# A change to a kernel

A Trainium2 kernel in raw Bass. Each change is traced through the code before it is run; then its result is given, and at the end why.

## The inputs

From the reference program:

~~~python
kernel_name = 'mk_macaron_d1_jaxref_r8_05fe4f'
~~~

The reference program's inputs, by name, type and shape:

~~~text
L0_attn_x: float32 [8, 512, 128]
L0_attn_Wq: float32 [128, 128]
L0_attn_Wk: float32 [128, 64]
L0_attn_Wv: float32 [128, 64]
L0_attn_Wo: float32 [128, 128]
L0_attn_head_scales: float32 [8]
L0_attn_head_dirs: float32 [8, 3]
L0_ffn_gate_w: float32 [16, 128]
L0_ffn_w1: float32 [16, 128, 512]
L0_ffn_w2: float32 [16, 512, 128]
~~~

## The kernel

This version passes the check below. Parts that the changes do not touch are left out, as marked.

~~~python
from contextlib import ExitStack
import numpy as np
import concourse.bass as bass
from concourse import mybir
F32 = mybir.dt.float32
BF16 = mybir.dt.bfloat16
I32 = mybir.dt.int32
ALU = mybir.AluOpType
ACT = mybir.ActivationFunctionType
X = mybir.AxisListType.X
P = 128
B, T, D = 8, 512, 128
TOKENS = B * T
TILES = TOKENS // P
TB = T // P
H, KV, HD = 8, 4, 16
G = H // KV
SINKS = 4
E, FF = 16, 512
CAP = 320
PAIRS = E // 2
HALF = P // 2
PC = 2 * CAP // P
EARLY = 3
FC = FF // P
ROW = D + 4
MEAN, RSTD, WEIGHT, TOKEN = D, D + 1, D + 2, D + 3
NOWHERE = 8000.0
EPS = 1e-5
SCALE = 0.25
MASKED = -1e30
PAYS = 4
RG = P // KV
HEADS = H + KV
SINK_FROM = 2
ST = TB - SINK_FROM
def constants():
# ... lines 38 to 40 left out
    def add(name, a):
        a = np.ascontiguousarray(a, np.float32).reshape(P, -1)
        tabs[name] = a
        cols[name] = a.shape[1]
# ... lines 45 to 54 left out
    row = np.arange(P)[:, None]
    sink_of = np.where(p % RG < SINKS, p % RG, -1)
    own_kv = (row // RG == np.arange(KV)[None, :]) & (row % RG < SINKS)
    add("own_kv", np.broadcast_to(own_kv[:, :, None], (P, KV, 2 * HD)))
    add("repeat", sink_of[None, :] == row)
    add("sink_rows", np.repeat((row // RG == np.arange(KV)[None, :]) & (row % RG < HD), SINKS, 1))
    add("sink_rows1", np.repeat((row // RG == np.arange(KV)[None, :]) & (row % RG <= HD), SINKS, 1))
    tabs16, cols16 = {}, {}
    def addh(name, a):
        tabs16[name] = np.ascontiguousarray(a, np.float32).reshape(P, -1)
        cols16[name] = tabs16[name].shape[1]
    addh("identb", np.eye(P))
    prev = np.where(p[None, :] > q[:, None], 0.0, MASKED)
    own = np.where(p[None, :] <= q[:, None], 0.0, MASKED)
    addh("window", np.concatenate([prev, own], 1))
    addh("turned_window", np.concatenate([prev.T, own.T], 1))
    prev_sinks = np.where(p[None, :] < SINKS, 0.0, prev)
    addh("window1", np.concatenate([prev_sinks, own], 1))
    addh("turned_window1", np.concatenate([prev_sinks.T, own.T], 1))
    addh("rolled_window", np.roll(np.concatenate([prev.T, own.T], 1), HALF, 0))
    addh("rolled_window1", np.roll(np.concatenate([prev_sinks.T, own.T], 1), HALF, 0))
    addh("upto", p[:, None] <= p[None, :])
    addh("ones", np.ones((P, P)))
    at, ath, o = {}, {}, 0
    for k, c in cols.items():
        at[k] = (o, o + c)
        o += c
    o = 0
    for k, c in cols16.items():
        ath[k] = (o, o + c)
        o += c
    bf16 = mybir.dt.np(BF16)
    return np.concatenate(list(tabs.values()), 1), at, np.concatenate(list(tabs16.values()), 1).astype(bf16), ath
class Count:
    def __init__(self, sem):
        self.sem, self.base, self.local, self.turn = sem, 0, 0, None
    def enter(self, turn, per):
        self.base, self.local, self.turn, self.per = self.value(), 0, turn, per
    def leave(self, turns):
        assert self.local == self.per, (self.sem, self.local, self.per)
        self.base, self.local, self.turn = self.base + turns * self.per, 0, None
    def value(self):
        at = self.base + self.local
        return at if self.turn is None else self.turn * self.per + at
    def up(self):
        self.local += 1
        return self.value()
class Bank:
    def __init__(self):
        self.last = None
    def take(self, eng, i, sem, reads, wait=lambda eng, s, value: eng.wait_ge(s, value)):
        if self.last is not None:
            s, value, at = self.last
            v = value(at if isinstance(at, int) == isinstance(i, int) else i - 1)
            if not isinstance(v, int) or v > 0:
                wait(eng, s, v)
        self.last = (sem, reads, i)
    def drain(self, eng, i):
        s, value, at = self.last
        eng.wait_ge(s, value(at if isinstance(at, int) else i - 1))
def macaron(nc, x, Wq, Wk, Wv, Wo, head_scales, head_dirs, gate_w, w1, w2, out):
    cf, at, ch, ath = constants()
# ... lines 117 to 119 left out
    slots_d = [nc.dram_tensor(f"slots{i}", (E * CAP, ROW), F32, kind="Internal").ap() for i in range(2)]
    x1_d = nc.dram_tensor("x1", (TOKENS, D), F32, kind="Internal").ap()
# ... lines 122 to 129 left out
    with ctx:
        def sb(name, shape, dt=F32):
            return ctx.enter_context(nc.sbuf_tensor(name, shape, dt))
        def sem(name):
            return ctx.enter_context(nc.semaphore(name))
# ... lines 135 to 137 left out
        tab16 = {k: cht[:, a:b] for k, (a, b) in ath.items()}
# ... lines 139 to 185 left out
        amv = sb("amv", [P, TB, 2])
        aveps = sb("aveps", [P, TB])
        arstd = sb("arstd", [P, TB])
        anbias = sb("anbias", [P, TB])
        an = sb("an", [P, TB, D])
        anT = sb("anT", [P, TB, P])
        qkv = sb("qkv", [P, TB, H + KV, HD])
        vall = sb("vall", [P, TILES, KV, HD])
        vaug = sb("vaug", [P, TB, KV, 2 * HD])
        roped = sb("roped", [P, TB, HEADS, HD])
        qk = [sb(f"qk{i}", [P, TB, HEADS, RG]) for i in range(3)]
        rtmp = sb("rtmp", [P, TB, H + KV, HD])
        dprod = sb("dprod", [P, TB, H, 3])
        dsum = sb("dsum", [P, TB, H])
        dscaled = sb("dscaled", [P, TB, H])
        qkT = sb("qkT", [P, TB, 3 * P])
        qnT = [sb(f"qnT{i}", [P, G, P]) for i in range(2)]
        ksink = sb("ksink", [P, KV * SINKS])
        mx = sb("mx", [P, H])
        junk = sb("junk", [P, H, 2 * P], BF16)
        nsink = sb("nsink", [P, H])
        ksinkb = sb("ksinkb", [P, KV, RG])
        psT = [sb(f"psT{i}", [P, G * P]) for i in range(2)]
        vsink = [sb(f"vsink{i}", [P, P]) for i in range(2)]
        probs = [sb(f"probs{i}", [P, KV, G, 2, P]) for i in range(2)]
        ou = sb("ou", [P, G, P])
        rden = sb("rden", [P, G, KV])
        on = sb("on", [P, D])
        oT = sb("oT", [P, P])
        sc = [ctx.enter_context(nc.psum_tensor(f"sc{i}", [P, 2, 512], F32)) for i in range(2)]
        b4, b5, b6, b7 = (ctx.enter_context(nc.psum_tensor(f"b{i}", [P, 512], F32)) for i in (4, 5, 6, 7))
        hid = [sc[0][:, 0, 0:CAP], sc[0][:, 1, 0:CAP], sc[1][:, 0, 0:CAP], sc[1][:, 1, 0:CAP]]
        yps = [b6[:, 0:CAP], b7[:, 0:CAP]]
        b7r, b7s, b7v = b7[:, D:2 * D], b7[:, 2 * D:2 * D + H * SINKS], b7[:, 3 * D:4 * D]
# ... lines 220 to 277 left out
        qk_copied = sem("qk_copied")
# ... lines 279 to 298 left out
        N_WEIGHTS = 8
        def wait(eng, s, value):
            if not isinstance(value, int) or value > 0:
                eng.wait_ge(s, value)
        def wait_apart(eng, s, value):
            if isinstance(value, int):
                return wait(eng, s, value)
            value = eng.to_reg(value)
            eng.wait_ge(tables_in, 48)
            eng.wait_ge(s, value)
        def has(i, n):
            return not isinstance(i, int) or 0 <= i < n
        def sweep(eng, step, start, lo, hi, stop, counts=()):
            for i in range(start, lo):
                step(i)
            with eng.Fori(lo, hi) as i:
                for c, per in counts:
                    c.enter(i - lo, per)
                step(i)
            for c, per in counts:
                c.leave(hi - lo)
            for i in range(hi, stop):
                step(i)
        def sweep2(eng, step, start, lo, hi, stop, counts=()):
            for i in range(start, lo):
                step(i, i // 2, i % 2)
            with eng.Fori(lo // 2, hi // 2) as j:
                for c, per in counts:
                    c.enter(j - lo // 2, per)
                for u in range(2):
                    step(j * 2 + u, j, u)
            for c, per in counts:
                c.leave((hi - lo) // 2)
            for i in range(hi, stop):
                step(i, i // 2, i % 2)
        E_LO, E_HI = 1, PAIRS - 1
        E2_LO, E2_HI = 2, PAIRS - 2
        HALVES = (range(0, TB // 2), range(TB // 2, TB))
        LAST = 2 * B - 1
        def scattered_of(b):
            return scattered[b % PAYS], 16 * TB * ((B + b) // PAYS)
        def tiles(n, k):
            return xall[:, bass.ds(n, k), :]
        def rotate(v, link, u, bb, turn=lambda: None):
            half, h = HD // 2, HEADS
            two = slice(2 * u, 2 * u + 2)
            v.memset(qk[bb % 3][:, two, 0:H, HD:HD + 1], 0.0)
            v.tensor_tensor(roped[:, two], qkv[:, two], cos4[:, two].unsqueeze(2).to_broadcast([P, 2, h, HD]), ALU.mult)
            v.tensor_tensor(rtmp[:, two, :, 0:half], qkv[:, two, :, half:], sin4[:, two, 0:half].unsqueeze(2).to_broadcast([P, 2, h, half]), ALU.mult)
            link(v.tensor_tensor(rtmp[:, two, :, half:], qkv[:, two, :, 0:half], sin4[:, two, half:].unsqueeze(2).to_broadcast([P, 2, h, half]), ALU.mult))
            turn()
            v.tensor_tensor(qk[bb % 3][:, two, :, 0:HD], roped[:, two], rtmp[:, two], ALU.add).then_inc(a_roped, 1)
        def sink_tile(b, t):
            return b * ST + t - SINK_FROM
        block = ctx.enter_context(nc.Block())
        @block.sync
        def _(sp):
            def load(b):
                wait(sp, x_in[b % 2], 16 * (b // 2))
                sp.dma_start(xall[:, TB * b:TB * (b + 1), :], x_b[b]).then_inc(x_in[b % 2], 16)
# ... lines 359 to 378 left out
            for g in range(G):
                sp.dma_start(dirs[:, KV * g:KV * (g + 1), :],
                             head_dirs.rearrange("(j g) c -> g j c", g=G)[g].unsqueeze(0).to_broadcast([P, KV, 3])).then_inc(weights_in, 16)
            sp.dma_start(hs[:, :], head_scales.unsqueeze(0).to_broadcast([P, H])).then_inc(weights_in, 16)
            sp.dma_start(x1_d, x_rows).then_inc(x_copied, 16)
            def experts(phase):
# ... lines 385 to 428 left out
        def _(pe):
            mm, turn = nc.tensor.matmul, nc.tensor.transpose
            bank4, bank5, bank6, bank7 = Bank(), Bank(), Bank(), Bank()
            def warm(n, into=sc[1][:, 1, :]):
                for _ in range(n):
                    mm(into, identb, cht[:, 0:512], start=True, stop=True)
# ... lines 435 to 437 left out
            def beside(eng, s, value):
                pass
            def r_turn(g, i, g_of, bank, ps, normed, ts=range(TB)):
                bank.take(pe, i, r_xnT, lambda i: g_of(i) + 1)
                for t in ts:
                    pe.wait_ge(r_xn, normed + (t + 1))
                    last = turn(ps[:, P * t:P * (t + 1)], xn[:, t, :], ident)
                last.then_inc(r_turned, 1)
            def r_logit(g, i, g_of, bank, ps, ts=range(TB), free=lambda eng, s, value: eng.wait_ge(s, value)):
                pe.wait_ge(r_xnT, g + 1)
                bank.take(pe, i, r_diff, lambda i: g_of(i) + 1, free)
                for t in ts:
                    last = mm(ps[:, E * t:E * (t + 1)], xnT[:, t, :], gwT[:, :], start=(t == ts[0]), stop=(t == ts[-1]), skip_group_check=True)
                last.then_inc(r_logits, 1)
            def r_ranks(g, i, g_of, bank, ps, ts=range(TB)):
                n = len(ts)
                pe.wait_ge(r_onehot, g + 1)
                if bank is not None:
                    bank.take(pe, i, r_based, lambda i: g_of(i) + 1)
                mm(ps[:, 0:n * E], tab16["upto"], onehot[:, ts[0]:ts[0] + n].rearrange("p t e -> p (t e)"), start=True, stop=False, skip_group_check=True)
                for t in range(n):
                    last = mm(ps[:, E * (t + 1):E * (n + 1)].rearrange("p (t e) -> p t e", e=E), tab16["ones"],
                              onehot[:, ts[0] + t:ts[0] + t + 1, :].to_broadcast([P, n - t, E]), start=False, stop=(t == n - 1), skip_group_check=True)
                last.then_inc(r_rank, 1)
            def route_step(k):
                if has(k + 1, B):
                    r_turn(k + 1, k, lambda i: i + 1, bank4, b4, (k + 1) * TB)
                if has(k, B):
                    r_ranks(k, k, lambda i: i, bank7, b7r)
                if has(k + 1, B):
                    r_logit(k + 1, k, lambda i: i + 1, bank5, b5)
            for k in range(-1, B):
                route_step(k)
            def experts(phase):
                g0 = PAIRS * phase
                def turn_in(p):
                    g = p + g0
                    wait(pe, e_rows, (max(g - 2, g0) if isinstance(p, int) else g - 2) * PC)
                    n = EARLY if isinstance(p, int) and p == 0 else 4
                    for c in range(PC):
                        pe.wait_ge(e_xn, g * PC + (c + 1))
                        last = turn(b4[:, P * c:P * (c + 1)] if c < n else b5[:, P * (c - n):P * (c - n + 1)], en[:, c, :], ident)
                        if n == EARLY and c == n - 1:
                            last.then_inc(e_early, 1)
                    last.then_inc(e_turned, 1)
                def up(p, a):
                    g = p + g0
                    pe.wait_ge(w1_in[a], (g + 1) * 16)
                    if a == 0:
                        pe.wait_ge(e_xT, g + 1)
                        if isinstance(p, int) and p == 0:
                            pe.wait_ge(e_early_xT, phase + 1)
                    for f in range(FC):
                        wait(pe, e_gelu, (g * 2 + a - 1) * FC + f + 1)
                        mm(hid[f], w1s[a][:, P * f:P * (f + 1)], enT[:, :, HALF * a:HALF * (a + 1)],
                           start=True, stop=True).then_inc(e_hid, 1)
                def down(p, a):
                    g = p + g0
                    pe.wait_ge(w2_in[a], (g + 1) * 16)
                    wait(pe, e_yT[a], g)
                    for f in range(FC):
                        pe.wait_ge(e_gelu, (g * 2 + a) * FC + f + 1)
                        last = mm(yps[a], w2s[a][:, f, :], hT[a][:, f, :], start=(f == 0), stop=(f == FC - 1))
                    last.then_inc(e_yps[a], 1)
                def turn_back(p):
                    g = p + g0
                    for a in range(2):
                        pe.wait_ge(e_yT[a], g + 1)
                    if has(p + 2, PAIRS):
                        pe.wait_ge(e_xT, g + 3)
                    else:
                        pe.wait_ge(e_rows, g * PC)
                    for c in range(PC):
                        last = turn(b4[:, P * c:P * (c + 1)] if c < 4 else b5[:, 0:P], yT[:, c, :], ident)
                    last.then_inc(e_back, 1)
                def step(p):
# ... lines 514 to 525 left out
                    if has(p, PAIRS):
                        down(p, 0)
                    if has(p - 1, PAIRS) and not (isinstance(p, int) and p == PAIRS - 1):
                        turn_back(p - 1)
                pe.wait_ge(scattered[PAYS - 1], 16 * TB * (B // PAYS) * (1 + phase))
                warm(8)
                sweep(pe, step, -1, E_LO, E_HI, PAIRS + 1)
            bank4.drain(pe, 0)
            bank5.drain(pe, 0)
            bank6.drain(pe, 0)
            bank7.drain(pe, 0)
            experts(0)
            pe.wait_ge(e_gelu, 2 * PAIRS * FC)
            pe.wait_ge(e_rows, PAIRS * PC)
            for a in range(2):
                pe.wait_ge(e_yT[a], PAIRS)
            pe.wait_ge(weights_in, 16 * N_WEIGHTS)
            pe.wait_ge(weights_scaled, 1)
            warm(40)
            def a_turn(bb, b):
                bank6.take(pe, b, a_xnT, lambda b: b + 4)
                for t in range(TB):
                    pe.wait_ge(a_xn, bb * TB + (t + 1))
                    last = turn(b6[:, P * t:P * (t + 1)], an[:, t, :], ident)
                last.then_inc(a_turned, 1)
            def a_project(bb, b, half):
                pe.wait_ge(a_xnT, bb + 1)
                bank6.take(pe, b, a_qkv_copied, lambda b: (b + 2) * 2 + half + 1)
                for u in range(2):
                    last = mm(b6[:, 2 * D * u:2 * D * (u + 1)], anT[:, 2 * half + u, :], wqkv[:, :],
                              start=(u == 0), stop=(u == 1), skip_group_check=True)
                last.then_inc(a_qkv, 1)
            def turn_qk(n, t, bb, b, d):
                pe.wait_ge(a_bent, bb * 2 + t // 2 + 1)
                bank4.take(pe, b, qk_copied, lambda b: b * TB + d + 1)
                for i in range(3):
                    last = turn(b4[:, P * i:P * (i + 1)], qk[bb % 3][:, t, KV * i:KV * (i + 1), :].rearrange("p h c -> p (h c)"), ident)
                last.then_inc(qk_turned, 1)
            def turn_qn(n, t, b):
                pe.wait_ge(nm_ready, n + 1)
                bank6.take(pe, b, qn_copied, lambda b: b * TB + t + 1)
                for g in range(G):
                    last = turn(b6[:, P * g:P * (g + 1)], qk[b % 3][:, t, KV * g:KV * (g + 1), :].rearrange("p h c -> p (h c)"), ident)
                last.then_inc(qn_turned, 1)
            def masks(n, t, h, maxed):
                wait(pe, s_maxed, maxed)
                for jj in range(2):
                    bank = sc[h][:, jj, :].rearrange("p (g k) -> p g k", g=G)
                    table = tab16[("rolled_window" if jj else "turned_window") + ("1" if t == 1 else "")]
                    for c in range(KV):
                        lo, hi = RG * c if t else P, P + RG * (c + 1)
                        at = (RG * c + HALF * jj) % P
                        mm(bank[RG * c:RG * (c + 1), :, lo:hi], identb[at:at + RG, at:at + RG],
                           table[at:at + RG, lo:hi].unsqueeze(1).to_broadcast([RG, G, hi - lo]),
                           start=True, stop=False, skip_group_check=True)
            def score(t, j, g):
                lo = 0 if t else P
                rows_j = slice(RG * j, RG * (j + 1))
                bank = sc[j // 2][:, j % 2, :].rearrange("p (g k) -> p g k", g=G)
                return mm(bank[:, g, lo:2 * P], qkT[rows_j, t, P * g:P * (g + 1)],
                          qkT[rows_j, t - 1:t + 1, G * P:] if t else qkT[rows_j, t, G * P:],
                          start=(g == 0), stop=(g == G - 1), skip_group_check=True)
            def turned_score(t, j, kb):
                rows_j = slice(RG * j, RG * (j + 1))
                bank = sc[j // 2][:, j % 2, :].rearrange("p (g b q) -> p g b q", b=2, g=G)
                return mm(bank[:, :, kb], qkT[rows_j, t - 1 + kb, G * P:], qnT[t % 2][rows_j], start=False, stop=(kb == 1), skip_group_check=True)
            def both_scores(c, tc, k, t, h):
                fresh_half, old_half = has(c, TILES), has(k, TILES)
                if old_half:
                    pe.wait_ge(qn_copied, k + 1)
                    masks(k, t, 1 - h, c * 2 + h if fresh_half else c * 2)
                if fresh_half:
                    pe.wait_ge(qk_copied, c + 1)
                    if c == 1:
                        pe.wait_ge(s_maxed, 1 + h)
                    wait(pe, st_exp, c * 2 - 3 + h)
                for i in range(2):
                    for jj in range(2):
                        if fresh_half:
                            last_s = score(tc, 2 * h + jj, i)
                            if i and jj:
                                last_s.then_inc(s_ready, 1)
                    for jj in range(2):
                        if old_half and (i or t):
                            last_t = turned_score(t, 2 * (1 - h) + jj, i)
                            if i and jj:
                                last_t.then_inc(st_ready, 1)
            def sink_scores(t, b, free):
                pe.wait_ge(a_ksink, b + 1)
                bank7.take(pe, b, nm_ready, lambda b: b * TB + t + 1, free)
                for g in range(G):
                    last = mm(b7s[:, KV * SINKS * g:KV * SINKS * (g + 1)], qkT[:, t, P * g:P * (g + 1)], ksink[:, :],
                              start=(g == 0), stop=(g == G - 1), skip_group_check=True)
                last.then_inc(sink_ready, 1)
            def turned_sinks(k, t, b):
                pe.wait_ge(qn_copied, k + 1)
                bank4.take(pe, b, ps_exp, lambda b: sink_tile(b, t) + 1)
                mm(b4[:, 0:G * P], ksinkb[:, :, :].rearrange("p j s -> p (j s)"), qnT[t % 2][:].rearrange("p g q -> p (g q)"), start=True, stop=True).then_inc(ps_ready, 1)
            def sink_values(b, free):
                bank7.take(pe, b, a_vsink, lambda b: b + 1, free)
                pe.wait_ge(v_copied, b * TB + 1)
                mm(b7v, tab["repeat"][0:SINKS, :],
                   vaug[0:SINKS, 0].rearrange("p j c -> p (j c)"), start=True, stop=True).then_inc(a_vs, 1)
            def values(n, t):
                pe.wait_ge(v_copied, n + 1)
                wait(pe, u_copied, n)
                wait(pe, o_normed, n)
# ... lines 633 to 641 left out
            def sink_product(t, bb):
                pe.wait_ge(ps_exp, sink_tile(bb, t) + 1)
                pe.wait_ge(a_vsink, bb + 1)
                mm(b5[:, 0:G * P], vsink[bb % 2][:, :], psT[t % 2][:, :], start=False, stop=True, skip_group_check=True).then_inc(pv_ready, 1)
            def turn_sums(n):
                pe.wait_ge(u_copied, n + 1)
                for g in range(G):
                    last = turn(b5[:, P * (G + g):P * (G + g + 1)], ou[:, g, :], ident)
                last.then_inc(u_turned, 1)
            def turn_out(n, b, d, t=0):
                pe.wait_ge(o_normed, n + 1)
                if t >= SINK_FROM:
                    pe.wait_ge(o_copied, n)
                else:
                    bank4.take(pe, b, o_copied, lambda b: b * TB + d + 1)
                turn(b4[:, 3 * P:4 * P], on[:, :], ident).then_inc(o_turned, 1)
            def project(n, b, d):
                pe.wait_ge(o_copied, n + 1)
                bank7.take(pe, b, x_added, lambda b: b * TB + d + 1)
                mm(b7[:, 0:D], oT[:, :], wo[:, :], start=True, stop=True).then_inc(wo_ready, 1)
            def step(b):
                for t in range(TB):
# ... lines 664 to 759 left out
        def _(act):
            act.wait_ge(gw_turned, 1)
            nc.scalar.copy(gwT[:, :], b6[:, 0:E]).then_inc(gw_copied, 1)
            def normalise(n0, dst, r, nb, done, which=range(TB)):
                for t in which:
                    nc.scalar.activation(dst[:, t, :], tiles(n0 + t, 1).rearrange("p a d -> p (a d)"), ACT.Identity,
                                         scale=r[:, t:t + 1], bias=nb[:, t:t + 1]).then_inc(done, 1)
            def r_norm_wait(g):
                wait_apart(act, r_turned, min(g, LAST))
                wait_apart(act, r_shift, g + 1)
            def r_copy(g, ps=b4, ts=range(TB)):
                act.wait_ge(r_turned, g + 1)
                wait(act, r_logits, min(g, LAST))
                nc.scalar.copy(xnT[:, ts[0]:ts[-1] + 1].rearrange("p t c -> p (t c)"), ps[:, P * ts[0]:P * (ts[-1] + 1)]).then_inc(r_xnT, 1)
            def r_exps(g, ts=range(TB)):
                act.wait_ge(r_diff, g + 1)
                some = slice(ts[0], ts[-1] + 1)
                nc.scalar.activation(lexp[:, some].rearrange("p t e -> p (t e)"), ldiff[:, some].rearrange("p t e -> p (t e)"), ACT.Exp).then_inc(r_exp, 1)
            def r_pay(b, ts=range(TB)):
                act.wait_ge(*scattered_of(b))
                nc.scalar.copy(pay[b % PAYS][:, ts[0]:ts[-1] + 1, 0:D], tiles(b * TB + ts[0], len(ts))).then_inc(r_payx, 1)
            def route_step(k):
                if has(k + 1, B):
                    r_norm_wait(k + 1)
                    normalise((k + 1) * TB, xn, rstd[k + 1], nbias, r_xn)
                    r_copy(k + 1)
                if has(k, B):
                    r_exps(k)
                    act.wait_ge(x_in[k % 2], 16 * (k // 2 + 1))
                    wait(act, scattered[k % PAYS], 16 * TB * (k // PAYS))
                    nc.scalar.copy(pay[k % PAYS][:, :, 0:D], tiles(k * TB, TB)).then_inc(r_payx, 1)
            for k in range(-1, B):
                route_step(k)
            def experts(phase):
# ... lines 794 to 796 left out
                wait(act, e_hid, g0 * (2 * FC))
                nc.scalar.copy(enT[:, EARLY:, :].rearrange("p c q -> p (c q)"), b5[:, 0:P * (PC - EARLY)]).then_inc(e_xT, 1)
                def gelus(p, a):
                    g = p + g0
                    wait(act, e_yps[a], g)
                    for f in range(FC):
                        act.wait_ge(e_hid, (g * 2 + a) * FC + f + 1)
                        nc.scalar.activation(hT[a][:, f, :], hid[f], ACT.Gelu_apprx_tanh).then_inc(e_gelu, 1)
                def y_copy(p, a):
                    g = p + g0
                    act.wait_ge(e_yps[a], g + 1)
                    wait(act, e_back, g)
                    nc.scalar.copy(yT[:, :, HALF * a:HALF * (a + 1)], yps[a].rearrange("p (c q) -> p c q", c=PC)).then_inc(e_yT[a], 1)
                def step(p):
                    if has(p, PAIRS):
                        gelus(p, 0)
                    if has(p - 1, PAIRS):
                        y_copy(p - 1, 1)
                    if has(p, PAIRS):
                        gelus(p, 1)
                        y_copy(p, 0)
# ... lines 818 to 821 left out
            def a_norm_wait(bb):
                wait_apart(act, a_turned, bb)
                wait_apart(act, a_shift, bb + 1)
            def qkv_copy(bb, half):
                act.wait_ge(a_qkv, bb * 2 + half + 1)
                wait(act, a_roped, bb * 2)
                ps = b6[:, :].rearrange("p (u h d) -> p u h d", u=2, d=HD)
                nc.scalar.copy(qkv[:, 2 * half:2 * half + 2], ps[:, :, 0:H + KV])
                nc.scalar.copy(vall[:, bass.ds(bb * TB + 2 * half, 2)].rearrange("p u k d -> p u (k d)"),
                               b6[:, :].rearrange("p (u c) -> p u c", u=2)[:, :, D + KV * HD:]).then_inc(a_qkv_copied, 1)
            def sums_copy(f):
                act.wait_ge(pv_ready, f + 1)
                wait(act, u_turned, f)
                nc.scalar.copy(ou[:].rearrange("p g q -> p (g q)"), b5[:, 0:G * P]).then_inc(u_copied, 1)
            def out_copy(f):
                act.wait_ge(o_turned, f + 1)
                wait(act, wo_ready, f)
                nc.scalar.copy(oT[:, :], b4[:, 3 * P:4 * P]).then_inc(o_copied, 1)
            def qk_copy(d, td):
                act.wait_ge(qk_turned, d + 1)
                nc.scalar.copy(qkT[:, td, :], b4[:, 0:3 * P]).then_inc(qk_copied, 1)
            def qn_copy(k, t):
                act.wait_ge(qn_turned, k + 1)
                nc.scalar.copy(qnT[t % 2][:].rearrange("p g q -> p (g q)"), b6[:, 0:G * P]).then_inc(qn_copied, 1)
            def exps(k, t, h):
                act.wait_ge(st_ready, k * 2 + h + 1)
                wait(act, pv_ready, k - 1)
                if t:
                    nc.scalar.activation(probs[t % 2][:, 2 * h:2 * h + 2].rearrange("p j g b q -> p j (g b q)"),
                                         sc[h][:], ACT.Exp).then_inc(st_exp, 1)
                else:
                    nc.scalar.activation(probs[0][:, 2 * h:2 * h + 2, :, 1].rearrange("p j g q -> p (j g) q"),
                                         sc[h][:].rearrange("p j (g b q) -> p (j g) b q", g=G, b=2)[:, :, 1], ACT.Exp).then_inc(st_exp, 1)
            def sink_exps(k, t, b):
                act.wait_ge(ps_ready, sink_tile(b, t) + 1)
                wait(act, pv_ready, k - 1)
                nc.scalar.activation(psT[t % 2][:, :], b4[:, 0:G * P], ACT.Exp).then_inc(ps_exp, 1)
            def anT_copy(bb):
                act.wait_ge(a_turned, bb + 1)
                wait(act, a_qkv, bb * 2)
                nc.scalar.copy(anT[:].rearrange("p t c -> p (t c)"), b6[:, :]).then_inc(a_xnT, 1)
            def step(b):
                for t in range(TB):
# ... lines 865 to 943 left out
        def _(dve):
            v = nc.vector
            chain = Count(vec_chain)
            def link(ins, wait=wait):
                ins.then_inc(vec_chain, 1)
                wait(dve, vec_chain, chain.up())
            def mark(ins):
                ins.then_inc(vec_chain, 1)
                return chain.up()
            def need(value):
                wait(dve, vec_chain, value)
            def fresh_ranks():
                v.tensor_copy(base[:, :], tab["base"])
                link(v.tensor_copy(tok_now[:, :], tab["token"]))
            def bn_stats(n0, st, ts):
                for t in ts:
                    ins = v.bn_stats(st[:, t, :], tiles(n0 + t, 1).rearrange("p a d -> p (a d)"))
                mark(ins)
            def aggregate(st, m, ve, done, ts=range(TB)):
                some = slice(ts[0], ts[-1] + 1)
                need(chain.value())
                for t in ts:
                    ins = v.bn_aggr(m[:, t, :], st[:, t, :])
                link(ins)
                v.tensor_scalar(ve[:, some], m[:, some, 1], EPS, None, ALU.add).then_inc(done, 1)
            def means(n0, st, m, ve, done, ts=range(TB)):
                bn_stats(n0, st, ts)
                aggregate(st, m, ve, done, ts)
            def shift(m, r, nb, done, ts=range(TB)):
                some = slice(ts[0], ts[-1] + 1)
                v.scalar_tensor_tensor(nb[:, some], m[:, some, 0], -1.0, r[:, some], ALU.mult, ALU.mult).then_inc(done, 1)
            def r_shift_of(g, s, ts=range(TB)):
                dve.wait_ge(r_rstd, g + 1)
                wait(dve, r_xn, min(g, LAST) * TB)
                shift(mv[s], rstd[s], nbias, r_shift, ts)
            def r_route(g, s, n, before, ps, ts=range(TB)):
                n_ts, some = len(ts), slice(ts[0], ts[-1] + 1)
                logits = ps[:, ts[0] * E:(ts[-1] + 1) * E].rearrange("p (t e) -> p t e", e=E)
                dve.wait_ge(r_logits, g + 1)
                largest = mark(v.tensor_reduce(lmax[:, some], logits, X, ALU.max))
                need(largest)
                v.tensor_tensor(ldiff[:, some], logits, lmax[:, some].unsqueeze(2).to_broadcast([P, n_ts, E]), ALU.subtract).then_inc(r_diff, 1)
                dve.wait_ge(r_diff, g + 1)
                candidates = mark(v.scalar_tensor_tensor(cand[:, some], ldiff[:, some], 0.0, tab["descend"].unsqueeze(1).to_broadcast([P, n_ts, E]), ALU.is_equal, ALU.mult))
                need(candidates)
                chosen = mark(v.tensor_reduce(first[:, some], cand[:, some], X, ALU.max))
                need(chosen)
                v.tensor_tensor(onehot[:, some], cand[:, some], first[:, some].unsqueeze(2).to_broadcast([P, n_ts, E]), ALU.is_equal).then_inc(r_onehot, 1)
                wait(dve, scattered[s], before)
                v.tensor_copy(pay[s][:, some, MEAN], mv[n][:, some, 0])
                v.tensor_copy(pay[s][:, some, RSTD], rstd[n][:, some])
                v.tensor_copy(pay[s][:, some, TOKEN], tok_now[:, some])
                v.tensor_scalar(tok_now[:, some], tok_now[:, some], float(T), None, ALU.add)
            def r_places(g, ps=b7r, ts=range(TB)):
                n_ts, some = len(ts), slice(ts[0], ts[-1] + 1)
                dve.wait_ge(r_rank, g + 1)
                link(v.tensor_tensor(place[:, some], ps[:, 0:n_ts * E].rearrange("p (t e) -> p t e", e=E),
                                     base[:, :].unsqueeze(1).to_broadcast([P, n_ts, E]), ALU.add))
                v.tensor_tensor(base[:, :], ps[:, n_ts * E:(n_ts + 1) * E], base[:, :], ALU.add).then_inc(r_based, 1)
            def r_own(g, ts=range(TB)):
                some = slice(ts[0], ts[-1] + 1)
                v.tensor_tensor(place[:, some], place[:, some], onehot[:, some], ALU.mult)
                dve.wait_ge(r_exp, g + 1)
                v.tensor_reduce(lsum[:, some], lexp[:, some], X, ALU.add)
                return mark(v.tensor_scalar(limit[:, some], first[:, some], -float(CAP), float((E + 1) * CAP), ALU.mult, ALU.add))
            def r_slot(g, s, own, ts=range(TB)):
                some = slice(ts[0], ts[-1] + 1)
                need(own)
                slotted = mark(v.tensor_reduce(slot[:, some], place[:, some], X, ALU.add))
                doubled = mark(v.tensor_scalar(lsum[:, some], lsum[:, some], 2.0, None, ALU.mult))
                need(slotted)
                link(v.tensor_tensor(valid[:, some], slot[:, some], limit[:, some], ALU.is_lt))
                v.reciprocal(pay[s][:, some, WEIGHT], lsum[:, some])
                link(v.scalar_tensor_tensor(slot[:, some], slot[:, some], NOWHERE, valid[:, some], ALU.subtract, ALU.mult))
                v.tensor_scalar(slot_i[s][:, some], slot[:, some], NOWHERE, None, ALU.add).then_inc(r_slots, 1)
            def r_place(g, s, ps=b7r, ts=range(TB)):
                r_places(g, ps, ts)
                r_slot(g, s, r_own(g, ts), ts)
            def r_means(k):
                dve.wait_ge(x_in[k % 2], 16 * (k // 2 + 1))
                means(k * TB, stats, mv[k], veps[k], r_var)
# ... lines 1025 to 1043 left out
            def experts(phase):
# ... lines 1045 to 1058 left out
                def copy_in(p):
                    g = p + g0
                    if isinstance(p, int) and p == 0:
                        dve.wait_ge(e_early, phase + 1)
                        wait(dve, e_hid, g * (2 * FC))
                        v.tensor_copy(enT[:, 0:EARLY, :].rearrange("p c q -> p (c q)"), b4[:, 0:P * EARLY]).then_inc(e_early_xT, 1)
                        return
                    dve.wait_ge(e_turned, g + 1)
                    wait(dve, e_hid, g * (2 * FC))
                    v.tensor_copy(enT[:, 0:4, :].rearrange("p c q -> p (c q)"), b4[:, :])
                    v.tensor_copy(enT[:, 4, :], b5[:, 0:P]).then_inc(e_xT, 1)
                def add_back(p, u, before):
                    g = p + g0
                    wait(dve, e_scattered[u], before * (16 * PC))
                    r = rows[:, bass.ds(p, 1)].rearrange("p a c w -> p (a c) w")
                    v.tensor_copy(ytok[u][:, :], r[:, :, TOKEN])
                    dve.wait_ge(e_back, g + 1)
                    for c in range(PC):
                        v.scalar_tensor_tensor(yrow[u][:, c, :], b4[:, P * c:P * (c + 1)] if c < 4 else b5[:, 0:P],
                                               r[:, c, WEIGHT:WEIGHT + 1], r[:, c, 0:D], ALU.mult, ALU.add).then_inc(e_rows, 1)
                def step(p, j, u):
                    if has(p + 1, PAIRS):
                        norm(p + 1)
                        copy_in(p + 1)
                    if has(p - 1, PAIRS):
                        add_back(p - 1, (u + 1) % 2, j + (u - 1) + g0 // 2)
# ... lines 1085 to 1091 left out
            def maxima(n, t, h):
                wait_apart(dve, s_ready, n * 2 + h + 1)
                if not h:
                    wait(dve, nm_ready, n)
                lo = 0 if t else P
                table = tab16["window1" if t == 1 else "window"]
                for i in range(H // 2):
                    jj, g = i // G, i % G
                    head = KV * g + 2 * h + jj
                    ins = v.tensor_tensor_reduce(junk[:, head, lo:], sc[h][:, jj, 2 * P * g + lo:2 * P * (g + 1)], table[:, lo:],
                                                 scale=1.0, scalar=MASKED, op0=ALU.add, op1=ALU.max, accum_out=mx[:, head:head + 1])
                ins.then_inc(s_maxed, 1)
            sinks = b7s.rearrange("p (h s) -> p h s", s=SINKS)
            def least(n, t, b):
                dve.wait_ge(s_maxed, n * 2 + 2)
                nm = qk[b % 3][:, t, 0:H, HD]
                if t >= SINK_FROM:
                    dve.wait_ge(sink_ready, sink_tile(b, t) + 1)
                    link(v.tensor_reduce(nsink[:, :], sinks, X, ALU.max, negate=True))
                    v.scalar_tensor_tensor(nm, mx[:, :], -1.0, nsink[:, :], ALU.mult, ALU.min).then_inc(nm_ready, 1)
                else:
                    v.tensor_scalar(nm, mx[:, :], -1.0, None, ALU.mult).then_inc(nm_ready, 1)
            def sink_keys(b):
                dve.wait_ge(qk_copied, b * TB + 1)
                wait(dve, sink_ready, b * ST)
                wait(dve, ps_ready, b * ST)
                k0 = qkT[:, 0, G * P:G * P + SINKS].unsqueeze(1).to_broadcast([P, KV, SINKS])
                v.tensor_tensor(ksinkb[:, :, 0:SINKS], k0, tab["sink_rows1"].rearrange("p (j s) -> p j s", s=SINKS), ALU.mult)
                v.tensor_tensor(ksink[:, :].rearrange("p (j s) -> p j s", s=SINKS), k0,
                                tab["sink_rows"].rearrange("p (j s) -> p j s", s=SINKS), ALU.mult).then_inc(a_ksink, 1)
            def bend(bb, two=slice(0, TB), roped_by=2):
                dve.wait_ge(a_roped, bb * 2 + roped_by)
                n = two.stop - two.start
                q3 = qk[bb % 3][:, two, 0:H, 0:3]
                d4 = dirs[:].unsqueeze(1).to_broadcast([P, n, H, 3])
                link(v.tensor_tensor(dprod[:, two], q3, d4, ALU.mult))
                link(v.tensor_reduce(dsum[:, two], dprod[:, two], X, ALU.add))
                link(v.tensor_tensor(dscaled[:, two], dsum[:, two], hs4[:].rearrange("p g j -> p (g j)").unsqueeze(1).to_broadcast([P, n, H]), ALU.mult))
                link(v.tensor_tensor(dprod[:, two], dscaled[:, two].unsqueeze(3).to_broadcast([P, n, H, 3]), d4, ALU.mult))
                v.tensor_tensor(q3, q3, dprod[:, two], ALU.add).then_inc(a_bent, n // 2)
            def add(n):
                dve.wait_ge(wo_ready, n + 1)
                xf = tiles(n, 1).rearrange("p a d -> p (a d)")
                v.tensor_tensor(xf, b7[:, 0:D], xf, ALU.add).then_inc(x_added, 1)
            def output(n):
                dve.wait_ge(u_turned, n + 1)
                o5 = b5[:, G * P:2 * G * P].rearrange("p (g j u d) -> p g j u d", g=G, u=2, d=HD)
                link(v.reciprocal(rden[:], o5[:, :, :, 1, 0]))
                wait(dve, o_turned, n)
                v.tensor_tensor(on[:, :].rearrange("p (j g d) -> p g j d", g=G, d=HD), o5[:, :, :, 0],
                                rden[:].unsqueeze(3).to_broadcast([P, G, KV, HD]), ALU.mult).then_inc(o_normed, 1)
            def r_means_half(h):
                dve.wait_ge(x_added, (B - 1) * TB + HALVES[h][-1] + 1)
                dve.wait_ge(r_xn, LAST * TB)
                means((B - 1) * TB, stats, mv[1], veps[1], r_var, HALVES[h])
            def a_stats(bb):
                dve.wait_ge(x1_in, (bb + 1) * 16)
                bn_stats(bb * TB, astats, range(TB))
            def a_means(bb):
                a_stats(bb)
                wait(dve, a_xn, bb * TB)
                aggregate(astats, amv, aveps, a_var)
            def a_shift_of(bb):
                dve.wait_ge(a_rstd, bb + 1)
                shift(amv, arstd, anbias, a_shift)
# ... lines 1157 to 1170 left out
            def sink_rows_of(b):
                dve.wait_ge(a_vs, b + 1)
                wait(dve, pv_ready, (b - 1) * TB)
                v.tensor_tensor(vsink[b % 2][:, :], b7v, tab["own_kv"], ALU.mult).then_inc(a_vsink, 1)
# ... lines 1175 to 1249 left out
        def _(pool):
            gp = nc.gpsimd
            chain = Count(pool_chain)
            def link(ins):
                ins.then_inc(pool_chain, 1)
                pool.wait_ge(pool_chain, chain.up())
# ... lines 1256 to 1263 left out
            def rstds(g, ve, r, var, done):
                pool.wait_ge(var, g + 1)
                gp.tensor_tensor(r[:, :], ve[:, :], nhalf[:, 0], ALU.pow).then_inc(done, 1)
            def rstds_of_two(g):
                pool.wait_ge(r_var, g + 2)
                gp.tensor_tensor(rstd_b[:, g:g + 2], veps_b[:, g:g + 2], nhalf[:], ALU.pow).then_inc(r_rstd, 2)
            def scatter(g, s, phase, which=range(TB)):
                wait_apart(pool, r_slots, g + 1)
                wait_apart(pool, r_payx, g + 1)
                for t in which:
                    gp.indirect_dma_start(out=slots_d[phase], out_offset=bass.IndirectOffsetOnAxis(ap=slot_i[s][:, t:t + 1], axis=0),
                                          in_=pay[s][:, t, :], in_offset=None, bounds_check=E * CAP - 1, oob_is_err=False).then_inc(scattered[s], 16)
            for k in range(3):
                rstds(k, veps[k], rstd[k], r_var, r_rstd)
# ... lines 1278 to 1284 left out
            def experts(phase):
                g0 = PAIRS * phase
                to = out_rows if phase else x1_d
                def step(p, j, u):
                    for c in range(PC):
                        wait_apart(pool, e_rows, (p + g0) * PC + (c + 1))
                        gp.indirect_dma_start(out=to, out_offset=bass.IndirectOffsetOnAxis(ap=ytok[u][:, c:c + 1], axis=0),
                                              in_=yrow[u][:, c, :], in_offset=None, bounds_check=TOKENS - 1, oob_is_err=False).then_inc(e_scattered[u], 16)
                sweep2(pool, step, 0, E2_LO, E2_HI, PAIRS)
            pool.wait_ge(x_copied, 16)
            experts(0)
            def rope(bb, u):
                wait(pool, a_bent, bb * 2)
                wait(pool, qn_turned, (bb - 2) * TB)
                pool.wait_ge(a_qkv_copied, bb * 2 + u + 1)
                if bb:
                    rotate(gp, link, u, bb)
                else:
                    rotate(gp, link, u, 0, lambda: pool.wait_ge(a_roped, 1))
            def value_rows(d):
                pool.wait_ge(a_qkv_copied, d // TB * 2 + 2)
                wait(pool, pv_ready, d - 2)
                gp.tensor_copy(vaug[:, d % TB, :, 0:HD], vall[:, bass.ds(d, 1)].rearrange("p a k d -> p (a k) d")).then_inc(v_copied, 1)
            def opening():
                rstds(0, aveps, arstd, a_var, a_rstd)
                rstds(1, aveps, arstd, a_var, a_rstd)
                pool.wait_ge(a_bent, 1)
                rope(0, 1)
                value_rows(0)
                value_rows(1)
                rstds(2, aveps, arstd, a_var, a_rstd)
                rope(1, 0)
                rope(1, 1)
                rstds(3, aveps, arstd, a_var, a_rstd)
# ... lines 1319 to 1340 left out
            def rstds_of_half(h):
                ts = HALVES[h]
                pool.wait_ge(r_var, LAST + h + 1)
                gp.tensor_tensor(rstd[1][:, ts[0]:ts[-1] + 1], veps[1][:, ts[0]:ts[-1] + 1], nhalf[:, 0, ts[0]:ts[-1] + 1], ALU.pow).then_inc(r_rstd, 1)
            def closing():
                rstds_of_half(0)
                scatter(LAST - 1, (B - 2) % PAYS, 1, (0,))
                rstds_of_half(1)
                scatter(LAST - 1, (B - 2) % PAYS, 1, (1, 2, 3))
                for h in range(2):
                    scatter(LAST + h, (B - 1) % PAYS, 1, HALVES[h])
# ... lines 1352 to 1357 left out
_INS = ["L0_attn_x", "L0_attn_Wq", "L0_attn_Wk", "L0_attn_Wv", "L0_attn_Wo", "L0_attn_head_scales", "L0_attn_head_dirs",
        "L0_ffn_gate_w", "L0_ffn_w1", "L0_ffn_w2"]
def kernel(**inputs):
# ... lines 1361 to 1366 left out
    for name in _INS:
        a = _np.ascontiguousarray(inputs[name])
        arrays[f"in_{name}"] = a
        args.append(nc.dram_tensor(f"in_{name}", a.shape, _mybir.dt.from_np(a.dtype), kind="ExternalInput").ap())
    out = nc.dram_tensor("out", (B, T, D), F32, kind="ExternalOutput").ap()
# ... lines 1372 to 1375 left out
~~~

## The check

Each version is built for the chip and then run in the instruction-level simulator with its race detector on. The run must end, and the outputs must be finite and agree with the reference within bounds. A version can fail by a data race, a semaphore race, a deadlock, NaN or inf, wrong values, a read of memory that it has not written, or a refusal by the build. The simulator fills memory that was never written with NaN and refuses most reads of bytes that still belong to an earlier tile. The race detector takes semaphore waits and drains, with what follows from them, as order. Queue order serves between TensorE's matmuls and transposes, except in the row-tile case below; on another engine it does not order a compute instruction's write after an earlier compute instruction's read, whatever the distance. It also counts as data races, when nothing orders them, two engines on one PSUM bank and 32-partition quadrant, reads included; two matmuls from different row tiles of one tiling mode into one bank and quadrant; and two Pool instructions in which different Q7 cores both read or both write the same 16 partitions, the cores being counted from each operand's start partition. A wait on an engine's compute instruction covers its earlier compute instructions. Most reads of SBUF or PSUM bytes last written under another tensor's name are refused, padding included.

## Change 1, to the kernel above

~~~diff
--- before.py
+++ after.py
@@ -67,12 +67,12 @@
     prev = np.where(p[None, :] > q[:, None], 0.0, MASKED)
     own = np.where(p[None, :] <= q[:, None], 0.0, MASKED)
     addh("window", np.concatenate([prev, own], 1))
-    addh("turned_window", np.concatenate([prev.T, own.T], 1))
     prev_sinks = np.where(p[None, :] < SINKS, 0.0, prev)
     addh("window1", np.concatenate([prev_sinks, own], 1))
-    addh("turned_window1", np.concatenate([prev_sinks.T, own.T], 1))
-    addh("rolled_window", np.roll(np.concatenate([prev.T, own.T], 1), HALF, 0))
-    addh("rolled_window1", np.roll(np.concatenate([prev_sinks.T, own.T], 1), HALF, 0))
+    for name, before in (("turned_window", prev), ("turned_window1", prev_sinks)):
+        turned = np.concatenate([before.T, own.T], 1)
+        part = np.concatenate([turned[RG * c:RG * (c + 1), RG * c:P + RG * (c + 1)] for c in range(KV)], 1)
+        addh(name, np.tile(part, (KV, 1)))
     addh("upto", p[:, None] <= p[None, :])
     addh("ones", np.ones((P, P)))
     at, ath, o = {}, {}, 0
@@ -198,7 +198,7 @@
         dprod = sb("dprod", [P, TB, H, 3])
         dsum = sb("dsum", [P, TB, H])
         dscaled = sb("dscaled", [P, TB, H])
-        qkT = sb("qkT", [P, TB, 3 * P])
+        qkT = sb("qkT", [P, G + 1, TB, P])
         qnT = [sb(f"qnT{i}", [P, G, P]) for i in range(2)]
         ksink = sb("ksink", [P, KV * SINKS])
         mx = sb("mx", [P, H])
@@ -541,7 +541,9 @@
                 pe.wait_ge(e_yT[a], PAIRS)
             pe.wait_ge(weights_in, 16 * N_WEIGHTS)
             pe.wait_ge(weights_scaled, 1)
-            warm(40)
+            for h in range(2):
+                for jj in range(2):
+                    warm(10, sc[h][:, jj, :])
             def a_turn(bb, b):
                 bank6.take(pe, b, a_xnT, lambda b: b + 4)
                 for t in range(TB):
@@ -571,24 +573,33 @@
                 wait(pe, s_maxed, maxed)
                 for jj in range(2):
                     bank = sc[h][:, jj, :].rearrange("p (g k) -> p g k", g=G)
-                    table = tab16[("rolled_window" if jj else "turned_window") + ("1" if t == 1 else "")]
+                    table = tab16["turned_window1" if t == 1 else "turned_window"]
+                    at = RG * (2 * h + jj)
                     for c in range(KV):
                         lo, hi = RG * c if t else P, P + RG * (c + 1)
-                        at = (RG * c + HALF * jj) % P
+                        part = (P + RG) * c - RG * c
                         mm(bank[RG * c:RG * (c + 1), :, lo:hi], identb[at:at + RG, at:at + RG],
-                           table[at:at + RG, lo:hi].unsqueeze(1).to_broadcast([RG, G, hi - lo]),
+                           table[at:at + RG, part + lo:part + hi].unsqueeze(1).to_broadcast([RG, G, hi - lo]),
                            start=True, stop=False, skip_group_check=True)
             def score(t, j, g):
-                lo = 0 if t else P
                 rows_j = slice(RG * j, RG * (j + 1))
                 bank = sc[j // 2][:, j % 2, :].rearrange("p (g k) -> p g k", g=G)
-                return mm(bank[:, g, lo:2 * P], qkT[rows_j, t, P * g:P * (g + 1)],
-                          qkT[rows_j, t - 1:t + 1, G * P:] if t else qkT[rows_j, t, G * P:],
-                          start=(g == 0), stop=(g == G - 1), skip_group_check=True)
-            def turned_score(t, j, kb):
+                keys = qkT[rows_j, G, max(t - 1, 0):t + 1].rearrange("p t k -> p (t k)")
+                skipped = 0 if t else P
+                for c in range(KV):
+                    lo, hi = (RG * c if t > 1 else 0) if t else P, P + RG * (c + 1)
+                    last = mm(bank[RG * c:RG * (c + 1), g, lo:hi], qkT[rows_j, g, t, RG * c:RG * (c + 1)], keys[:, lo - skipped:hi - skipped],
+                              start=(g == 0), stop=(g == G - 1), skip_group_check=True)
+                return last
+            def turned_score(t, j, i):
                 rows_j = slice(RG * j, RG * (j + 1))
-                bank = sc[j // 2][:, j % 2, :].rearrange("p (g b q) -> p g b q", b=2, g=G)
-                return mm(bank[:, :, kb], qkT[rows_j, t - 1 + kb, G * P:], qnT[t % 2][rows_j], start=False, stop=(kb == 1), skip_group_check=True)
+                bank = sc[j // 2][:, j % 2, :].rearrange("p (g b q) -> p g b q", g=G, b=2)
+                for c in range(KV):
+                    kb = i if c < KV // 2 or not t else 1 - i
+                    lo, hi = (RG * c, P) if kb else (0, P if t == 1 and c == 0 else RG * (c + 1))
+                    last = mm(bank[RG * c:RG * (c + 1), :, kb, lo:hi], qkT[rows_j, G, t - 1 + kb, RG * c:RG * (c + 1)], qnT[t % 2][rows_j][:, :, lo:hi],
+                              start=False, stop=(i == 1), skip_group_check=True)
+                return last
             def both_scores(c, tc, k, t, h):
                 fresh_half, old_half = has(c, TILES), has(k, TILES)
                 if old_half:
@@ -614,7 +625,7 @@
                 pe.wait_ge(a_ksink, b + 1)
                 bank7.take(pe, b, nm_ready, lambda b: b * TB + t + 1, free)
                 for g in range(G):
-                    last = mm(b7s[:, KV * SINKS * g:KV * SINKS * (g + 1)], qkT[:, t, P * g:P * (g + 1)], ksink[:, :],
+                    last = mm(b7s[:, KV * SINKS * g:KV * SINKS * (g + 1)], qkT[:, g, t, :], ksink[:, :],
                               start=(g == 0), stop=(g == G - 1), skip_group_check=True)
                 last.then_inc(sink_ready, 1)
             def turned_sinks(k, t, b):
@@ -839,7 +850,7 @@
                 nc.scalar.copy(oT[:, :], b4[:, 3 * P:4 * P]).then_inc(o_copied, 1)
             def qk_copy(d, td):
                 act.wait_ge(qk_turned, d + 1)
-                nc.scalar.copy(qkT[:, td, :], b4[:, 0:3 * P]).then_inc(qk_copied, 1)
+                nc.scalar.copy(qkT[:, :, td, :], b4[:, 0:3 * P].rearrange("p (i k) -> p i k", i=G + 1)).then_inc(qk_copied, 1)
             def qn_copy(k, t):
                 act.wait_ge(qn_turned, k + 1)
                 nc.scalar.copy(qnT[t % 2][:].rearrange("p g q -> p (g q)"), b6[:, 0:G * P]).then_inc(qn_copied, 1)
@@ -1115,7 +1126,7 @@
                 dve.wait_ge(qk_copied, b * TB + 1)
                 wait(dve, sink_ready, b * ST)
                 wait(dve, ps_ready, b * ST)
-                k0 = qkT[:, 0, G * P:G * P + SINKS].unsqueeze(1).to_broadcast([P, KV, SINKS])
+                k0 = qkT[:, G, 0, 0:SINKS].unsqueeze(1).to_broadcast([P, KV, SINKS])
                 v.tensor_tensor(ksinkb[:, :, 0:SINKS], k0, tab["sink_rows1"].rearrange("p (j s) -> p j s", s=SINKS), ALU.mult)
                 v.tensor_tensor(ksink[:, :].rearrange("p (j s) -> p j s", s=SINKS), k0,
                                 tab["sink_rows"].rearrange("p (j s) -> p j s", s=SINKS), ALU.mult).then_inc(a_ksink, 1)
~~~

### Trace

1. Hunks in order.
 - `constants`: `turned_window` and `turned_window1` become [32, 640] packed blocks tiled four times; the two `rolled_window` tables go.
 - `qkT`: [P, TB, 384] becomes [P, 3, TB, P].
 - `warm(40)` into `sc[1][:, 1]` becomes 10 per bank over all four `sc` banks.
 - `masks`: one row tile per bank, and new table columns.
 - `score`: four column-tile matmuls with trimmed key ranges.
 - `turned_score`: four column-tile matmuls with trimmed query ranges, and a `kb` that depends on `c`.
 - `sink_scores`, `qk_copy`, `sink_keys`: re-indexed to the new `qkT`.

2. Table packing. RG = 32, KV = 4, G = 2. Block c is `turned[32c:32c+32, 32c:160+32c]`, width 160, at column 160c. The use has `part = (P + RG) * c - RG * c` = 128c.
 - t ≥ 1: lo = 32c gives 160c, and hi = 160+32c gives 160c+160, which is the block exactly.
 - t = 0: lo = 128 gives 128c+128, which is offset 128-32c in the block, i.e. column 128; hi ends at 160(c+1).
 `np.tile(part, (KV, 1))` gives 128 rows, so rows `at:at+32` hold the same 32 rows for each `at`, and `identb[at:at+RG, at:at+RG]` passes them through unchanged. The moving count is at most 2·160 = 320, within a bank. The values match the old ones.

3. Table size. The bf16 table goes from 128+6·256+256 = 1920 columns to 128+512+1280+256 = 2176, which is 512 B more per partition. `cht[:, 0:512]` now holds identb, window and half of window1, all finite. The `cht` declaration is left out; growth is small.

4. Row tiles. Could two row tiles meet in one bank and quadrant? `masks` on `sc[h][:, jj]` uses `at = RG * (2 * h + jj)`, row tile j = 2h+jj. `score` and `turned_score` write `sc[j // 2][:, j % 2]` from `rows_j`, row tile j. The attention matmuls (`masks`, `score`, `turned_score`) feed each of these banks from one row tile only, so queue order serves. The full-height warm matmuls are of another tiling mode. No conflict.

5. Turned scores, coverage by key group c. The output partition is the key. Mask: prev [32c,128) and own [0,32c+32). Scores: kb = 0 covers [0,32c+32), kb = 1 covers [32c,128). For c = 0, t = 2: prev scores [0,32), mask [0,128); own mask [0,32), scores [0,128). For c = 3: prev scores [0,128), mask [96,128); own mask [0,128), scores [96,128). The union is all 256 columns for every c. A column with mask but no score is all -1e30: prev needs key > q, and q ≥ 32c+32 excludes it; own needs key ≤ q, and q < 32c excludes it. A column without mask is wholly visible. At t = 1 the four sinks lie in c = 0 and stay visible to every q; `P if t == 1 and c == 0` widens that score to 128. Later tiles take sinks through `turned_sinks`. Correct.

6. Does each kb occur once? t ≥ 1: c < 2 takes kb = 0 then 1, c ≥ 2 takes 1 then 0. t = 0: only i = 1 runs, and `or not t` gives kb = 1 and `qkT` slot 0. `exps` at t = 0 reads only b = 1. Nothing is missing.

7. Written bits. Each mask matmul has `start=True` on its own quadrant c and covers both g at once, so bits clear once per bank and quadrant. The turned scores with `start=False` add where the mask lies and overwrite elsewhere. By the Trainium skill's PSUM page bits are per quadrant and column; every output here fills its whole 32-partition quadrant, so no partial quadrant arises. In `score`, g = 0 has `start` for each c, and g = 1 finds its columns clear and overwrites; g = 0 and g = 1 occupy disjoint column halves.

8. Fresh score ranges. The output partition is the query. t > 1: columns [32c,160+32c); the visible keys are prev > q ≥ 32c and own ≤ q < 32c+32. t = 1: lo = 0 keeps the sinks. t = 0: `skipped` = 128, so keys run [0,32c+32) of a 128-wide view. For t ≥ 1 `qkT[rows_j, G, t-1:t+1]` is contiguous over (t, k), so the flattening is legal and spans 256.

9. `maxima` still reads `sc[h][:, jj, 2P*g+lo : 2P*(g+1)]`, including columns `score` no longer writes. Is NaN read? For c = 0, t = 0 the columns [160,256) of each g are not written by `score`. The expert phase writes only columns 0:320 of three of the banks, so columns 320:512 could be unwritten there. The new warm writes `sc[h][:, jj, :]` in full, 512 columns in all four banks, under the tensors' own names, before the first score. Later stale values are turned scores, earlier scores or about -1e30. `op0=ALU.add` with a window entry of -1e30 gives at worst about -2e30, finite in fp32 and in the bf16 `junk`, and each row has a visible key, so the maximum is unchanged.

10. Is the stale data ordered with that read? `wait_apart(dve, s_ready, n * 2 + h + 1)` waits on a later PE instruction, and the Trainium skill's TensorE page has matmuls complete in program order. `last_s` is now the c = 3 matmul of jj = 1, g = 1, the last issued for that half. Covered.

11. Warm into more banks. Its older readers are the gelus of experts(0), which read `hid`, all in `sc`. `pe.wait_ge(e_gelu, 2 * PAIRS * FC)` = 64 is the full count of that phase and stands before the warm. No race.

12. Reuse waits. `masks` keeps `wait(pe, s_maxed, maxed)`, fresh scores keep `wait(pe, st_exp, c * 2 - 3 + h)`, and the increments stay one per half. New writes are subsets of the old ranges in the same banks, so the old waits cover them against the other engines' reads.

13. `qkT` layout. `qk_copy` writes `qkT[:, :, td, :]`, three runs of 128, from `b4[:, 0:384]` viewed as (i k); ScalarE reading PSUM and writing SBUF is legal. Readers take `g, t`, `G, t` and `G, 0, 0:SINKS`: the same logical elements as before. The runs of one td now interleave with those of others; does a copy of td touch a slot being read? The element sets for different td are disjoint, so the hazards are those of the former layout. Only a detector using bounding ranges could object. Uses in left-out lines cannot be checked.

14. Operand legality. `score` is fp32 with K = 32, M = 32 at quadrant starts 0, 32, 64, 96; outputs start at 32c, moving rows at 32j. These are the tile positions the TensorE page allows. It does not say fp32 is barred from column tiles.

15. Weighing. Tables, coverage, bits and order agree. The riskiest new access is the `maxima` read of columns that `score` leaves alone; it is closed by `warm(10, sc[h][:, jj, :])` together with the -1e30 window entries. Remaining doubt is a builder rule on small fp32 tiles or an unseen use of `qkT`. The forecast is a pass.

Verdict before the run: it passes the check (chance of passing: 86 in 100).

### Result

The version passed the check. It also gave the right result on a Trainium2 chip.

## Why change 1 passed

A near version failed with a data race:

~~~text
PsumBankConflict: PSUM bank conflict (core 0): PE WRITE(sc0) and the earlier PE WRITE(sc0) both use PSUM bank 0, partitions 32-63, and nothing orders them: the earlier instruction is PE instruction #458 and engine PE is only synchronized with PE instructions through #452. PSUM collision: two Tensor Engine matmuls from different row tiles (stationary operands at SBUF partitions 32 and 0, tiling mode 32x32) write the same PSUM bank quadrant (partitions 32-63 and 32-63) without ordering. The PE array runs different row tiles of one tiling mode concurrently; on trn2 this is NRT error 1004 (PSUM_COLLISION) at 4 or more fp32 columns per matmul and silently wrong sums at 1-2 columns.
[cut]
~~~

From that version to this one:

~~~diff
--- before.py
+++ after.py
@@ -68,10 +68,10 @@
     own = np.where(p[None, :] <= q[:, None], 0.0, MASKED)
     addh("window", np.concatenate([prev, own], 1))
-    addh("turned_window", np.concatenate([prev.T, own.T], 1))
     prev_sinks = np.where(p[None, :] < SINKS, 0.0, prev)
     addh("window1", np.concatenate([prev_sinks, own], 1))
-    addh("turned_window1", np.concatenate([prev_sinks.T, own.T], 1))
-    addh("rolled_window", np.roll(np.concatenate([prev.T, own.T], 1), HALF, 0))
-    addh("rolled_window1", np.roll(np.concatenate([prev_sinks.T, own.T], 1), HALF, 0))
+    for name, before in (("turned_window", prev), ("turned_window1", prev_sinks)):
+        turned = np.concatenate([before.T, own.T], 1)
+        part = np.concatenate([turned[RG * c:RG * (c + 1), RG * c:P + RG * (c + 1)] for c in range(KV)], 1)
+        addh(name, np.tile(part, (KV, 1)))
     addh("upto", p[:, None] <= p[None, :])
     addh("ones", np.ones((P, P)))
@@ -574,10 +574,11 @@
                 for jj in range(2):
                     bank = sc[h][:, jj, :].rearrange("p (g k) -> p g k", g=G)
-                    table = tab16[("rolled_window" if jj else "turned_window") + ("1" if t == 1 else "")]
+                    table = tab16["turned_window1" if t == 1 else "turned_window"]
+                    at = RG * (2 * h + jj)
                     for c in range(KV):
                         lo, hi = RG * c if t else P, P + RG * (c + 1)
-                        at = (RG * c + HALF * jj) % P
+                        part = (P + RG) * c - RG * c
                         mm(bank[RG * c:RG * (c + 1), :, lo:hi], identb[at:at + RG, at:at + RG],
-                           table[at:at + RG, lo:hi].unsqueeze(1).to_broadcast([RG, G, hi - lo]),
+                           table[at:at + RG, part + lo:part + hi].unsqueeze(1).to_broadcast([RG, G, hi - lo]),
                            start=True, stop=False, skip_group_check=True)
             def score(t, j, g):
~~~

The easiest place to break was one PSUM bank of `sc` fed by two row tiles. `score` and `turned_score` take both operands from `rows_j`, so bank `sc[j // 2][:, j % 2]` is fed from partitions 32j. They now issue 32x32 column tiles, the same tiling mode as the masks. `at = RG * (2 * h + jj)` gives the masks that row tile j too, and `np.tile(part, (KV, 1))` puts the needed table rows on every quadrant. One row tile per bank remains for masks and scores, so queue order serves.

The near version kept `at = (RG * c + HALF * jj) % P`. With h = 0, jj = 0, c = 1 the mask's stationary operand starts at partition 32 and writes bank 0, partitions 32-63. The j = 0, c = 1 score matmuls write there from partition 0. The message gives exactly these starts, bank and quadrant; the pair is likely that mask and a `turned_score` or `score` matmul.

The starting kernel has the same `at`, but its `score` and `turned_score` write all 128 output partitions from 32 rows. That is another tiling mode than the 32x32 masks, and the checker's rule concerns row tiles of one mode. The deciding rule is in the message; the Trainium skill's PSUM page agrees that such writes collide.

The trace in hindsight. Step 4 decided the case: each `sc` bank gets one row tile, 2h+jj for masks and j for scores, which is what the near version lacked. Step 15 ranks the `maxima` read of unwritten columns as the riskiest place; the near run shows the row tile was at least as sharp. The pass settles the doubts of steps 13 and 14 for the simulator and build: the interleaved `qkT` slots raised no race, and fp32 column tiles of 32 were accepted. The chip run gave the right result as well. Steps 3 and 13 leaned on left-out lines, the `cht` declaration and unseen uses of `qkT`.

To carry over. When matmuls into a PSUM bank are cut into smaller column tiles, compare the stationary start partition of every matmul that writes that bank and quadrant, mask or seed matmuls included, since they may now share one tiling mode with different row tiles.
